# A change to a kernel

A Trainium2 kernel in raw Bass. Each change is traced through the code before it is run; then its result is given, and at the end why.

## The inputs

The reference program's inputs, by name, type and shape:

~~~text
L0_attn_hidden_states: float32 [8, 1024, 256]
L0_attn_cos: float32 [256, 16]
L0_attn_sin: float32 [256, 16]
L0_attn_wq: float32 [256, 256]
L0_attn_bq: float32 [256]
L0_attn_wk: float32 [256, 256]
L0_attn_wv: float32 [256, 256]
L0_attn_bv: float32 [256]
L0_attn_wo: float32 [256, 256]
L0_attn_bo: float32 [256]
L0_ffn_gate_w: float32 [16, 256]
L0_ffn_Wg: float32 [16, 512, 256]
L0_ffn_Wu: float32 [16, 512, 256]
L0_ffn_Wd: float32 [16, 256, 512]
L0_ffn_Ws_g: float32 [512, 256]
L0_ffn_Ws_u: float32 [512, 256]
L0_ffn_Ws_d: float32 [256, 512]
~~~

## The kernel

This version passes the check below. Parts that the changes do not touch are left out, as marked.

~~~python
import concourse.bass as bass
from concourse import mybir
from contextlib import ExitStack
F32 = mybir.dt.float32
BF16 = mybir.dt.bfloat16
# ... lines 6 to 11 stand in the diff
P = 128
QUAD = 32
EPS = 1e-5
NEWTON_STEPS = 3
RSQRT_MAGIC = float(0x5F3759DF)
D, F, E = 256, 512, 16
class Tally:
    def __init__(self, sem, base=0):
        self.sem, self.base, self.n = sem, base, 0
    def inc(self, instruction):
        instruction.then_inc(self.sem, 1)
        self.n += 1
    def wait(self, engine):
        engine.wait_ge(self.sem, self.base + self.n)
def rsqrt_step(nc, k, y, tmp, half, squares):
    if k == 0:
        return nc.vector.tensor_scalar(tmp, squares, 1.0 / D, EPS, ALU.mult, ALU.add)
    if k == 1:
        nc.vector.tensor_scalar(half, tmp, -0.5, None, ALU.mult)
        return nc.vector.tensor_scalar(y.bitcast(I32), tmp.bitcast(I32), 1, None, ALU.logical_shift_right)
    if k == 2:
        return nc.vector.tensor_scalar(y.bitcast(I32), y.bitcast(I32), -1.0, RSQRT_MAGIC, ALU.mult, ALU.add)
    if k % 3 == 0:
        return nc.vector.tensor_tensor(tmp, y, y, ALU.mult)
    if k % 3 == 1:
        return nc.vector.tensor_tensor(tmp, tmp, half, ALU.mult)
    return nc.vector.scalar_tensor_tensor(y, tmp, 1.5, y, ALU.add, ALU.mult)
RSQRT_STEPS = 3 + 3 * NEWTON_STEPS
def three(nc, out, hi, lo, stationary, moving, first, last):
    a_hi, a_lo = hi[0][stationary], lo[0][stationary]
    b_hi, b_lo = hi[1][moving], lo[1][moving]
    nc.tensor.matmul(out, a_hi, b_hi, start=first, stop=False)
    nc.tensor.matmul(out, a_hi, b_lo, start=False, stop=False)
    return nc.tensor.matmul(out, a_lo, b_hi, start=False, stop=last)
def attention(nc, d, ident, SC, B):
    H, NH, HD = 256, 16, 16
    T = 1024
    TT = T // P
    G = NH // 4
    KH = H // P
    STEPS = G * 2 * TT
    UNITS = 2 * G
    LEAD, LAG = 12, 2
    ROPE_TILES = 2
    ROT = 4
    RING = 3
    P_STEPS = 3
    LAST = B * STEPS
    CHECKS = 32 * UNITS * B
    TILES = (6, 7, 0, 1, 2, 3, 4, 5)
    BESIDE = {0: (-1, "aot", 0, 0), 1: (-1, "aot", 1, 0), 3: (0, "v", 7),
              5: (-1, "proj", 0), 7: (-1, "aot", 0, 1), 8: (-1, "aot", 1, 1), 9: (-1, "proj", 1),
              10: (-1, "proj", 2), 11: (-1, "proj", 3), 12: (-1, "proj", 4), 13: (-1, "proj", 5),
              16: (-1, "proj", 6), 18: (-1, "proj", 7), 19: (1, "xt", 0, 0),
              20: (1, "xt", 1, 0), 21: (1, "xt", 0, 1), 23: (1, "xt", 1, 1), 24: (1, "q", 6), 25: (1, "k", 6),
              26: (1, "q", 7), 27: (1, "k", 7), 28: (1, "q", 0), 29: (1, "k", 0), 31: (1, "q", 1),
              32: (1, "k", 1), 33: (1, "q", 2), 34: (1, "k", 2), 35: (1, "q", 3), 36: (1, "k", 3), 37: (-1, "x2t", 0, 0),
              39: (-1, "x2t", 1, 0), 40: (1, "q", 4), 41: (-1, "x2t", 0, 1), 42: (-1, "x2t", 1, 1),
              43: (1, "k", 4), 44: (1, "q", 5), 45: (1, "k", 5), 47: (-1, "lg", 0), 48: (-1, "lg", 1), 49: (-1, "lg", 2),
              50: (-1, "lg", 3),
              51: (1, "v", 0), 52: (1, "v", 1), 53: (1, "v", 2),
              55: (1, "v", 3), 58: (1, "v", 4), 59: (1, "v", 5), 60: (1, "v", 6),
              }
    FIRST = {61: (1, "v", 0), 52: (1, "v", 1), 53: (1, "v", 2), 55: (1, "v", 3),
             58: (1, "v", 4), 59: (1, "v", 5), 60: (1, "v", 6), }
    EARLY = (0, 1, 2, 3, 6, 7, 8, 9)
    LATE = (51, 53, 54, 55, 57, 58, 59, 62)
    def beside(V):
        b, S = V // STEPS, V % STEPS
# ... lines 81 to 99 left out
    assert len(PLACE) == len(ORDER)
# ... lines 101 to 106 left out
    with ctx:
        def sb(name, shape, dt):
            return ctx.enter_context(nc.sbuf_tensor("sb_" + name, shape, dt))
        def sem(name):
            return ctx.enter_context(nc.semaphore(name))
        WH = sb("WH", [P, KH, 4 * H], FR)
        WL = sb("WL", [P, KH, 4 * H], FR)
        gw = sb("gw", [P, KH, E], F32)
# ... lines 115 to 124 left out
        XH = sb("XH", [P, KH, T], FR)
        XL = sb("XL", [P, KH, T], FR)
        XT = sb("XT", [P, KH, T], F32)
# ... lines 128 to 140 left out
        LG = sb("LG", [P, TT, E], F32)
# ... lines 142 to 159 left out
        shifted = sb("shifted", [P, TT, E], F32)
# ... lines 161 to 214 left out
        def _(sp):
# ... lines 216 to 218 left out
            sp.dma_start(ident[:], d["ident"]).then_inc(ident_in, 16)
# ... lines 220 to 228 left out
            def load_next(b):
                sp.wait_ge(rot_done, done(("xt", b - 1, 1, 1)))
                sp.dma_start(XA[:], rows("x", b)).then_inc(xa_in, 16)
# ... lines 232 to 238 left out
            def store_turned(b):
                sp.wait_ge(rot_done, done(("x2t", b, KH - 1, 1)))
                sp.dma_start(d["xn2T"][bass.ds(b * H, H), :].rearrange("(k p) t -> p k t", p=P), XT[:]).then_inc(xt2_out, 16)
# ... lines 242 to 259 left out
            load_next(1)
# ... lines 261 to 263 left out
            for b in range(B):
# ... lines 265 to 272 left out
                if b + 2 < B:
                    load_next(b + 2)
# ... lines 275 to 297 left out
        def _(pool):
# ... lines 299 to 341 left out
            def split(item, hi, lo, ready):
# ... lines 343 to 345 left out
                own.inc(nc.gpsimd.tensor_copy(hi[:, h, c], XT[:, h, c]))
                own.wait(pool)
                nc.gpsimd.tensor_tensor(lo[:, h, c], XT[:, h, c], hi[:, h, c].bitcast(F32), ALU.subtract).then_inc(ready, 1)
# ... lines 349 to 434 left out
            def shift_logits(b):
# ... lines 436 to 438 left out
                nc.gpsimd.tensor_tensor(shifted[:], LG[:], top[:].unsqueeze(2).to_broadcast([P, TT, E]),
                                        ALU.subtract).then_inc(shifted_ready, 1)
            def scores(b):
                pool.wait_ge(total_ready, b + 1)
                nc.gpsimd.tensor_tensor(SC[:, :, b * E:b * E + E], powers[:],
                                        total[:].unsqueeze(2).to_broadcast([P, TT, E]), ALU.mult).then_inc(scored, 1)
# ... lines 445 to 454 left out
            for V in range(LAST):
# ... lines 456 to 461 left out
                for item in beside(V):
# ... lines 463 to 466 left out
                    elif item[0] == "xt":
                        split(item, XH, XL, xs_ready)
# ... lines 469 to 498 left out
        def _(dve):
# ... lines 500 to 521 left out
            def split(item, hi, lo, ready):
# ... lines 523 to 525 left out
                own.inc(nc.vector.tensor_copy(hi[:, h, c], XT[:, h, c]))
                own.wait(dve)
                nc.vector.tensor_tensor(lo[:, h, c], XT[:, h, c], hi[:, h, c].bitcast(F32), ALU.subtract).then_inc(ready, 1)
# ... lines 529 to 569 left out
            for n, (_, _, h, half) in enumerate(HEAD[:4]):
# ... lines 571 to 573 left out
                nc.vector.tensor_tensor(XL[:, h, c], XT[:, h, c], XH[:, h, c].bitcast(F32), ALU.subtract
# ... lines 575 to 644 left out
        def _(act):
            act.wait_ge(w_in, 64)
            nc.scalar.copy(WH[:], W_raw[:]).then_inc(wh_ready, 1)
            def empty(item):
                n = PLACE[item]
                R = rot[n % ROT]
# ... lines 651 to 657 left out
                elif kind in ("xt", "aot", "x2t"):
# ... lines 659 to 667 left out
                    if kind == "xt" and b == 0:
                        nc.scalar.copy(XH[:, h, 512 * half:512 * half + 512], R[:]).then_inc(first_high, 1)
                    out = nc.scalar.copy(XT[:, h, 512 * half:512 * half + 512], R[:])
                elif kind == "q":
# ... lines 672 to 675 left out
                    out = nc.scalar.copy(QS[n % 2][:], R[:, 0:H])
                elif kind == "k":
# ... lines 678 to 680 left out
                    out = nc.scalar.copy(KP[:, :, i, :, 0:HD], R[:, 0:H].rearrange("p (g j c) -> p g j c", j=4, c=HD))
                elif kind == "v":
# ... lines 683 to 685 left out
                    out = nc.scalar.copy(VA[b % 2][:, i, :, 0:HD], R[:, 0:H].rearrange("p (h c) -> p h c", c=HD))
                elif kind == "ot":
# ... lines 688 to 690 left out
                    out = nc.scalar.copy(AR[:], R[:].rearrange("p (a c) -> p a c", c=QUAD)[:, :, 0:HD + 1])
                elif kind == "bo":
                    out = nc.scalar.copy(PJ[0][:], R[:, 0:H])
                elif kind == "proj":
# ... lines 695 to 699 left out
                    out = nc.scalar.copy(PJ[i % 4][:], R[:, 0:H])
                elif kind == "lg":
# ... lines 702 to 704 left out
                    out = nc.scalar.copy(LG[:, 2 * n:2 * n + 2, :], R[:, 0:2 * E].rearrange("p (t e) -> p t e", e=E))
                out.then_inc(rot_done, 1)
            def evacuate(unit):
                act.wait_ge(pv_done, 8 * (unit + 1))
                nc.scalar.copy(OT[:], pv_bank[:]).then_inc(ot_ready, 1)
# ... lines 710 to 713 left out
            nc.scalar.activation(act_scratch[:], ident[:, 0:1], ACT.Exp)
# ... lines 715 to 731 left out
        def _(pe):
# ... lines 733 to 738 left out
            def turned(R, src, h, half):
                for m in range(4):
                    out = nc.tensor.transpose(R[:, P * m:P * m + P], src[:, 4 * half + m, P * h:P * h + P], ident[:])
                return out
            def fill(item):
                R = bank(item)
                kind = item[0]
                if kind == "xt":
                    _, b, h, half = item
                    pe.wait_ge(xn_ready[half], 2 * (b + 1))
                    out = turned(R, XA, h, half)
                elif kind == "aot":
                    _, b, h, half = item
                    pe.wait_ge(ao_ready, UNITS * b + UNITS - 1 + half)
                    out = turned(R, AO, h, half)
                elif kind == "x2t":
                    _, b, h, half = item
                    pe.wait_ge(xn2_ready[half], 2 * (b + 1))
                    out = turned(R, XN2, h, half)
                elif kind in ("q", "k", "v"):
# ... lines 759 to 763 left out
                    for h in range(KH):
                        out = three(nc, R[:, 0:H], (XH, WH), (XL, WL), (slice(None), h, slice(P * i, P * i + P)),
# ... lines 766 to 770 left out
                elif kind == "ot":
                    pe.wait_ge(ot_ready, UNITS * item[1] + item[2] + 1)
                    for m in range(4):
                        out = nc.tensor.transpose(R[:, P * m:P * m + P], OT[:, P * m:P * m + P], ident[:])
# ... lines 775 to 780 left out
                elif kind == "lg":
                    _, b, n = item
                    pe.wait_ge(rot_done, done(("x2t", b, 1, n // 2)))
                    for m in range(2):
                        i = 2 * n + m
                        for h in range(KH):
                            out = nc.tensor.matmul(R[:, E * m:E * m + E], XT[:, h, P * i:P * i + P], gw[:, h, :],
# ... lines 788 to 801 left out
            def score_turned(V, j):
# ... lines 803 to 806 left out
                R = bank(("ex", V, j))
                r = head(j)
                nc.tensor.matmul(R[:], KT[g][r, P * kt:P * kt + P], QT[g][r, 512 * qh:512 * qh + 512], start=True, stop=True,
                                 tile_position=(r.start, 0)).then_inc(rot_full, 1)
            def weigh_values(V):
                unit, kt = V // 8, V % 8
                b, g = unit // UNITS, unit % UNITS // 2
                if kt == 0 and unit:
                    pe.wait_ge(ot_ready, unit)
                pe.wait_ge(rot_done, done(("ex", V, 3)))
                for j in range(4):
                    out = nc.tensor.matmul(pv_bank[head(j), :], VA[b % 2][:, kt, 4 * g + j, :], PR[V % P_STEPS][:, j, :],
                                           start=(kt == 0), stop=(kt == TT - 1))
                out.then_inc(pv_done, 1)
            for item in HEAD:
                fill(item)
            for V in range(-LEAD, LAST):
                m = 4 * (V + LEAD)
                if m < CHECKS:
                    score_rows(m)
                    score_rows(m + 1)
                if V >= 0:
                    for j in range(2):
                        score_turned(V, j)
                if V >= LAG:
                    weigh_values(V - LAG)
                if m < CHECKS:
                    score_rows(m + 2)
                    score_rows(m + 3)
                if V >= 0:
                    for j in range(2, 4):
                        score_turned(V, j)
                for item in beside(V):
                    fill(item)
            for V in range(LAST - LAG, LAST):
                weigh_values(V)
            for item in TAIL:
                fill(item)
KD, KF = D // P, F // P
CAP = 128
def feed_forward(nc, d, ident, SC, B):
    T = 1024
    TT = T // P
    BE = B * E
    CT = 4
    N = CT * P
    RS, RE = B, E // 2
    KS, KE = 2, 4
    SHARED = RS * KS
    ROUNDS = CAP // 8
    THREES, TWOS = 4, 2
    STORED = 16 * RS
    ROWS = 16 * CT
    ctx = ExitStack()
    with ctx:
        def sb(name, shape, dt):
            return ctx.enter_context(nc.sbuf_tensor("ff_" + name, shape, dt))
        def sem(name):
            return ctx.enter_context(nc.semaphore("ff_" + name))
        shapes = [[P, KD, F], [P, KD, F], [P, KF, D]]
        W = [sb(f"W{i}", shape, F32) for i, shape in enumerate(shapes)]
        WH, WL = [[[sb(f"W{part}{q}{i}", shape, FR) for i, shape in enumerate(shapes)] for q in range(2)] for part in "HL"]
        XG = [sb(f"XG{c}", [P, CT, D], F32) for c in range(2)]
        XT = [x[:].rearrange("p t d -> p (t d)").rearrange("p (k n) -> p k n", k=KD) for x in XG]
        XH = [sb(f"XH{c}", [P, KD, N], FR) for c in range(2)]
        XL = [sb(f"XL{c}", [P, KD, N], FR) for c in range(2)]
        GL = [sb(f"GL{c}", [P, N], F32) for c in range(2)]
        HF = [sb(f"HF{c}", [P, N], F32) for c in range(2)]
        HH = [sb(f"HH{c}", [P, KF, N], FR) for c in range(2)]
# ... lines 876 to 881 stand in the diff
        indf = sb("indf", [BE, CAP], F32)
        row0 = sb("row0", [BE, 1], F32)
        v8 = sb("v8", [BE, 8], F32)
        i8 = sb("i8", [BE, 8], U32)
        dve_scratch = sb("dve_scratch", [P, 1], F32)
        taken_scores = sb("taken_scores", [P, B, E], F32)
        taken_rows = sb("taken_rows", [P, B, E], U32)
        rows_in = sb("rows_in", [P, B], U32)
        rows_out = sb("rows_out", [P, B], U32)
        WC = [sb(f"WC{q}", [P, B], F32) for q in range(2)]
        pool_scratch = sb("pool_scratch", [P, 1], F32)
        gu = [ctx.enter_context(nc.psum_tensor(f"ff_gu{i}", [P, 2, 512], F32)) for i in range(2)]
        turned = ctx.enter_context(nc.psum_tensor("ff_turned", [P, KD, 512], F32))
        y = ctx.enter_context(nc.psum_tensor("ff_y", [P, 2, 512], F32))
        row0_in = sem("row0_in")
        w_in = [sem(f"w_in{i}") for i in range(3)]
        wh_ready = sem("wh_ready")
        wl_ready = sem("wl_ready")
# ... lines 900 to 906 stand in the diff
        gelu_ready = sem("gelu_ready")
        hf_ready = sem("hf_ready")
        hh_ready = sem("hh_ready")
        hl_ready = sem("hl_ready")
        y_full = sem("y_full")
        ys_ready = sem("ys_ready")
        shared_out = [sem(f"shared_out{c}") for c in range(2)]
        scattered = [sem(f"scattered{c}") for c in range(2)]
        ic_ready = sem("ic_ready")
        oc_ready = sem("oc_ready")
        wc_ready = sem("wc_ready")
        settled = sem("settled")
        sct_full = sem("sct_full")
        sct_ready = sem("sct_ready")
        sel_ready = sem("sel_ready")
        sel_full = sem("sel_full")
        lists_ready = sem("lists_ready")
        own_sem = sem("own")
        block = ctx.enter_context(nc.Block())
        def groups(engine, body, R, upto=None, since=0):
            upto = R if upto is None else upto
            if since == 0:
                body(0, True, False)
                since = 1
            if min(upto, R - 1) > since:
                with engine.Fori(since, min(upto, R - 1)) as r:
                    body(r, False, False)
            if upto == R:
                body(R - 1, False, True)
        def known(n, least):
            return isinstance(n, int) and n < least
        class Chunk:
            def __init__(self, shared, r, k):
                self.shared, self.r, self.k, self.c = shared, r, k, k % 2
                self.n = KS * r + k if shared else SHARED + KE * r + k
                self.nth = r if shared else 2 * r + k // 2
                self.expert = None if shared else 2 * r + k // 2
                self.q = 1 if shared else k // 2 % 2
                self.turn = 0 if shared else self.expert + 1
                self.x_in = shared_in[self.c] if shared else gathered[self.c]
                self.x_count = (16 if shared else 16 * CT) * (self.nth + 1)
                self.ys_before = self.n if shared else SHARED + CT * (self.n - SHARED)
        def following(ch, last):
            if ch.shared:
                if ch.k < KS - 1:
                    return Chunk(True, ch.r, ch.k + 1)
                return Chunk(False, 0, 0) if last else Chunk(True, ch.r + 1, 0)
            if ch.k < KE - 1:
                return Chunk(False, ch.r, ch.k + 1)
            return None if last else Chunk(False, ch.r + 1, 0)
        def before(ch, first):
            if ch.shared:
                if ch.k:
                    return Chunk(True, ch.r, ch.k - 1)
                return None if first else Chunk(True, ch.r - 1, KS - 1)
# ... lines 962 to 967 stand in the diff
            if last and ch.k >= 2:
                return None
            return ch.expert + 1, 1 - ch.q
        def turn_of(e):
            return 0 if e is None else e + 1
        @block.sync
        def _(sp):
            def weights_at(e):
                if e is None:
                    return [d["SgT"], d["SuT"], d["SdT"]]
                return [d["WgT"][bass.ds(e * D, D), :], d["WuT"][bass.ds(e * D, D), :], d["WdT"][bass.ds(e * F, F), :]]
            def load_weights(e):
                for i, src in enumerate(weights_at(e)):
                    sp.dma_start(W[i][:], src.rearrange("(k p) n -> p k n", p=P)).then_inc(w_in[i], 16)
            def rows(name, n):
                return d[name][bass.ds(n * N, N), :].rearrange("(i p) h -> p i h", p=P)
            def load(r, k):
                n = r * KS + k
                if not known(n, 2):
                    sp.wait_ge(xl_ready, n - 1)
                sp.dma_start(XT[k % 2], d["xn2T"][bass.ds(r * D, D), N * k:N * k + N].rearrange("(k p) t -> p k t", p=P)
                             ).then_inc(shared_in[k % 2], 16)
            def load_x1(r, k):
                n = r * KS + k
                if not known(n, 2):
                    sp.wait_ge(ys_ready, n - 1)
                sp.dma_start(X1[k % 2][:], rows("out", n)).then_inc(x1_in[k % 2], 16)
            def store(r, k):
                n = r * KS + k
                sp.wait_ge(ys_ready, n + 1)
                sp.dma_start(rows("out", n), YS[k % 2][:]).then_inc(shared_out[k % 2], 16)
            load(0, 0)
            load_weights(None)
            sp.dma_start(row0[:], d["row0"][0:BE, :]).then_inc(row0_in, 16)
            load(0, 1)
# ... lines 1003 to 1008 stand in the diff
                        load(r + 1, k)
                    if not (first and k == 0):
# ... lines 1011 to 1026 stand in the diff
                if not isinstance(own.base, int) or own.base + own.n > 0:
                    own.wait(pool)
                own.inc(nc.gpsimd.tensor_tensor(pool_scratch[:], ident[:, 0:1], ident[:, 0:1], ALU.mult))
            def take_rows(to, e, own, taken):
                settle(own)
                nc.gpsimd.tensor_copy(to[:], taken_rows[:, :, bass.ds(e, 1)].rearrange("p b a -> p (b a)")
                                      ).then_inc(taken, 1)
                pool.wait_ge(taken, e + 1)
            def gather(ch, own):
                if ch.k % 2 == 0:
                    if not known(ch.expert, 1):
# ... lines 1038 to 1047 stand in the diff
                    nc.gpsimd.indirect_dma_start(
                        out=XG[ch.c][:, t, :], out_offset=None, in_=d["xn2"],
                        in_offset=bass.IndirectOffsetOnAxis(ap=rows_in[:, b:b + 1], axis=0)).then_inc(gathered[ch.c], 16)
            def scatter(ch, own):
                if ch.k % 2 == 0:
                    for c in range(2):
                        if known(ch.expert, 1):
                            pool.wait_ge(shared_out[c], STORED)
                        else:
                            pool.wait_ge(scattered[c], ROWS * ch.expert)
                    take_rows(rows_out, ch.expert, own, oc_ready)
                pool.wait_ge(ys_ready, ch.ys_before + CT)
                settle(own)
                for t in range(CT):
                    b = CT * (ch.k % 2) + t
                    nc.gpsimd.indirect_dma_start(
                        out=d["out"], out_offset=bass.IndirectOffsetOnAxis(ap=rows_out[:, b:b + 1], axis=0),
                        in_=YS[ch.c][:, t, :], in_offset=None, compute_op=ALU.add).then_inc(scattered[ch.c], 16)
            pool.wait_ge(lists_ready, 1)
            own = Tally(settled)
            gather(Chunk(False, 0, 0), own)
            gather(Chunk(False, 0, 1), own)
            HEAD = own.n
            PER = 2 * KE + 2 * (KE // 2)
            def group(r, first, last):
                own = Tally(settled, HEAD if first else HEAD + r * PER - 1)
                for k in range(KE):
                    if not (last and k >= KE - 2):
                        gather(Chunk(False, r if k < KE - 2 else r + 1, (k + 2) % KE), own)
                    if not (first and k == 0):
                        scatter(Chunk(False, r if k else r - 1, (k - 1) % KE), own)
            groups(pool, group, RE)
            own = Tally(settled, HEAD + RE * PER - 1 - 3)
            scatter(Chunk(False, RE - 1, KE - 1), own)
            for c in range(2):
                pool.wait_ge(scattered[c], ROWS * E)
        @block.scalar
        def _(act):
            def split_weights(e, q, i):
                act.wait_ge(w_in[i], 16 * (turn_of(e) + 1))
                nc.scalar.copy(WH[q][i][:], W[i][:]).then_inc(wh_ready, 1)
# ... lines 1089 to 1100 stand in the diff
            def high(ch, f):
                act.wait_ge(hf_ready, KF * ch.n + f + 1)
                nc.scalar.copy(HH[ch.c][:, f, :], HF[f % 2][:]).then_inc(hh_ready, 1)
            def chunk(ch, last):
                after = following(ch, last)
                coming = coming_expert(ch, last)
                gelu(ch, 0)
                gelu(ch, 1)
# ... lines 1109 to 1114 stand in the diff
                high(ch, 2)
                if coming and ch.k % 2 == 0:
                    if not known(ch.n, 1):
                        act.wait_ge(y_full, ch.n)
                    split_weights(*coming, 0)
                elif coming:
                    split_weights(*coming, 2)
                high(ch, 3)
                if coming and ch.k % 2 == 0:
                    split_weights(*coming, 1)
            split_weights(None, 1, 0)
            split_weights(None, 1, 1)
            split_tokens(Chunk(True, 0, 0))
            split_weights(None, 1, 2)
            groups(act, lambda r, first, last: [chunk(Chunk(True, r, k), last) for k in range(KS)], RS)
            groups(act, lambda r, first, last: [chunk(Chunk(False, r, k), last) for k in range(KE)], RE)
        @block.vector
        def _(dve):
            def split_weights(e, q, i):
                dve.wait_ge(wh_ready, 3 * turn_of(e) + i + 1)
                nc.vector.tensor_tensor(WL[q][i][:], W[i][:], WH[q][i][:].bitcast(F32),
                                        ALU.subtract).then_inc(wl_ready, 1)
            def take_scores(e, q):
                if not known(e, 2):
                    dve.wait_ge(ys_ready, SHARED + CT * 2 * (e - 1))
                nc.vector.tensor_copy(WC[q][:], taken_scores[:, :, bass.ds(e, 1)].rearrange("p b a -> p (b a)")
# ... lines 1141 to 1148 stand in the diff
                    dve.wait_ge(hl_ready, i - 1)
                dve.wait_ge(gelu_ready, i + 1)
                nc.vector.tensor_tensor(HF[f % 2][:], GL[f % 2][:], gu[f % 2][:, 1, 0:N], ALU.mult).then_inc(hf_ready, 1)
            def low(ch, f):
                dve.wait_ge(hh_ready, KF * ch.n + f + 1)
                nc.vector.tensor_tensor(HL[ch.c][:, f, :], HF[f % 2][:], HH[ch.c][:, f, :].bitcast(F32),
                                        ALU.subtract).then_inc(hl_ready, 1)
            def result(ch):
                dve.wait_ge(y_full, ch.n + 1)
                if ch.shared and not known(ch.n, 2):
                    dve.wait_ge(shared_out[ch.c], 16 * ch.nth)
                elif not ch.shared and known(ch.n, SHARED + 2):
                    dve.wait_ge(shared_out[ch.c], STORED)
                elif not ch.shared:
                    dve.wait_ge(scattered[ch.c], ROWS * ch.nth)
                yv = y[:].rearrange("p a (c n) -> p (a c) n", n=D)
                if ch.shared:
                    dve.wait_ge(x1_in[ch.c], 16 * (ch.nth + 1))
                    nc.vector.tensor_tensor(YS[ch.c][:], yv, X1[ch.c][:], ALU.add).then_inc(ys_ready, 1)
                else:
                    dve.wait_ge(wc_ready, ch.expert + 1)
                    for t in range(CT):
                        b = CT * (ch.k % 2) + t
                        nc.vector.tensor_scalar(YS[ch.c][:, t, :], yv[:, t, :], WC[ch.q][:, b:b + 1],
                                                None, ALU.mult).then_inc(ys_ready, 1)
            def select(s, part, own):
                own.wait(dve)
                if part == 0:
                    nc.vector.memset(dve_scratch[:], 0.0)
                    own.inc(nc.vector.max(v8[:], sct[:]))
                elif part == 1:
                    nc.vector.tensor_copy(vals[:, bass.ds(8 * s, 8)], v8[:])
                    own.inc(nc.vector.max_index(i8[:], v8[:], sct[:]))
                else:
                    nc.vector.tensor_copy(inds[:, bass.ds(8 * s, 8)], i8[:])
                    own.inc(nc.vector.match_replace(sct[:], v8[:], sct[:], -1.0))
            def chunk(ch, first, last, own=None, s=0, parts=range(0)):
                def choose(n, more=False):
                    for p in parts[n:] if more else parts[n:n + 1]:
                        select(s + p // 3, p % 3, own)
                after = following(ch, last)
                past = before(ch, first)
                coming = coming_expert(ch, last)
                product(ch, 0)
                product(ch, 1)
# ... lines 1194 to 1199 stand in the diff
                    result(past)
                product(ch, 2)
                low(ch, 1)
                product(ch, 3)
                low(ch, 2)
                if coming:
                    split_weights(*coming, 0 if ch.k % 2 == 0 else 2)
                if coming and ch.k % 2 == 1:
                    take_scores(*coming)
                low(ch, 3)
                if coming and ch.k % 2 == 0:
                    split_weights(*coming, 1)
                choose(2, True)
            split_weights(None, 1, 0)
            split_weights(None, 1, 1)
            split_tokens(Chunk(True, 0, 0))
            split_weights(None, 1, 2)
            dve.wait_ge(sct_full, 1)
            nc.vector.tensor_copy(sct[:], y[0:BE].rearrange("p a n -> p (a n)")).then_inc(sct_ready, 1)
            dve.wait_ge(sct_ready, 1)
            def three_rounds(r, first, last):
                own = Tally(own_sem, 9 * r)
                chunk(Chunk(True, r, 0), first, last, own, 3 * r, range(0, 5))
                chunk(Chunk(True, r, 1), False, last, own, 3 * r, range(5, 9))
            def two_rounds(r, first, last):
                s = 3 * THREES + 2 * (r - THREES)
                own = Tally(own_sem, 3 * s)
                chunk(Chunk(True, r, 0), False, last, own, s, range(0, 3))
                chunk(Chunk(True, r, 1), False, last, own, s, range(3, 6))
            def shared_group(r, first, last):
                for k in range(KS):
                    chunk(Chunk(True, r, k), first and k == 0, last)
            def group(r, first, last):
                for k in range(KE):
                    chunk(Chunk(False, r, k), first and k == 0, last)
            assert 3 * THREES + 2 * TWOS == ROUNDS
            groups(dve, three_rounds, RS, THREES)
            groups(dve, two_rounds, RS, THREES + TWOS, THREES)
            own = Tally(own_sem, 3 * ROUNDS)
            own.wait(dve)
            own.inc(nc.vector.tensor_copy(indf[:], inds[:]))
# ... lines 1241 to 1266 stand in the diff
                    pe.wait_ge(hf_ready, i - 1)
                for m in range(2):
                    for c in range(KD):
                        out = three(nc, gu[f % 2][:, m, 0:N], (WH[ch.q][m], XH[ch.c]), (WL[ch.q][m], XL[ch.c]),
                                    (slice(None), c, slice(P * f, P * f + P)), (slice(None), c, slice(None)),
                                    c == 0, c == KD - 1)
                out.then_inc(gu_full, 1)
            def need_weights(ch, i):
                if not ch.shared or known(ch.n, 1):
                    pe.wait_ge(wl_ready, 3 * ch.turn + i)
            def down(ch):
                pe.wait_ge(hl_ready, KF * (ch.n + 1))
                need_weights(ch, 3)
                if known(ch.n, 1):
                    pe.wait_ge(sct_ready, 1)
                else:
                    pe.wait_ge(ys_ready, ch.ys_before)
                for t in range(CT):
                    for f in range(KF):
                        out = three(nc, y[:, t // 2, D * (t % 2):D * (t % 2) + D], (HH[ch.c], WH[ch.q][2]), (HL[ch.c], WL[ch.q][2]),
                                    (slice(None), f, slice(P * t, P * t + P)), (slice(None), f, slice(None)),
# ... lines 1288 to 1302 stand in the diff
                up(ch, 3)
            for t in range(TT):
                out = nc.tensor.transpose(y[0:BE, t // 4, P * (t % 4):P * (t % 4) + P], SC[:, t, :], ident[:])
            out.then_inc(sct_full, 1)
            def shared_group(r, first, last):
                for k in range(KS):
                    chunk(Chunk(True, r, k), first and k == 0, last)
# ... lines 1310 to 1319 stand in the diff
def program(nc, d, B):
    d["xn2T"] = nc.dram_tensor("xn2T", (B * D, 1024), F32, kind="Internal").ap()
    with ExitStack() as ctx:
        SC = ctx.enter_context(nc.sbuf_tensor("gate_scores", [P, 1024 // P, B * E], F32))
        ident = ctx.enter_context(nc.sbuf_tensor("identity", [P, P], F32))
        attention(nc, d, ident, SC, B)
        feed_forward(nc, d, ident, SC, B)
def kernel(**inputs):
    import numpy as np
    import concourse.bacc as bacc
    from concourse.bass_utils import run_bass_kernel_spmd
    a = {n.split("_", 2)[2]: np.asarray(v) for n, v in inputs.items()}
    B, T, H = a["hidden_states"].shape
    arrays = {
        "x": a["hidden_states"].reshape(B * T, H),
        **{n: a[n] for n in ("cos", "sin", "wq", "bq", "wk", "wv", "bv", "wo", "bo")},
        "gwT": a["gate_w"].T,
        "WgT": a["Wg"].transpose(0, 2, 1).reshape(E * D, F), "WuT": a["Wu"].transpose(0, 2, 1).reshape(E * D, F),
        "WdT": a["Wd"].transpose(0, 2, 1).reshape(E * F, D),
        "SgT": a["Ws_g"].T, "SuT": a["Ws_u"].T, "SdT": a["Ws_d"].T,
        "ident": np.eye(P, dtype=np.float32),
        "row0": np.repeat(np.arange(B), E)[:, None].astype(np.float32) * np.float32(T),
    }
    arrays = {n: np.ascontiguousarray(v) for n, v in arrays.items()}
    nc = bacc.Bacc("TRN2", target_bir_lowering=False, num_devices=1)
    d = {n: nc.dram_tensor(n, v.shape, mybir.dt.from_np(v.dtype), kind="ExternalInput").ap() for n, v in arrays.items()}
    d["xn2"] = nc.dram_tensor("xn2", (B * T, H), F32, kind="Internal").ap()
    d["out"] = nc.dram_tensor("out", (B * T, H), F32, kind="ExternalOutput").ap()
    program(nc, d, B)
    r = run_bass_kernel_spmd(nc, [arrays], core_ids=[0])
    return r.results[0]["out"].reshape(B, T, H)
~~~

## The check

Each version is built for the chip and then run in the instruction-level simulator with its race detector on. The run must end, and the outputs must be finite and agree with the reference within bounds. A version can fail by a data race, a semaphore race, a deadlock, NaN or inf, wrong values, a read of memory that it has not written, or a refusal by the build. The simulator fills memory that was never written with NaN and refuses most reads of bytes that still belong to an earlier tile. The race detector takes semaphore waits and drains, with what follows from them, as order. Queue order serves between TensorE's matmuls and transposes, except in the row-tile case below; on another engine it does not order a compute instruction's write after an earlier compute instruction's read, whatever the distance. It also counts as data races, when nothing orders them, two engines on one PSUM bank and 32-partition quadrant, reads included; two matmuls from different row tiles of one tiling mode into one bank and quadrant; and two Pool instructions in which different Q7 cores both read or both write the same 16 partitions, the cores being counted from each operand's start partition. A wait on an engine's compute instruction covers its earlier compute instructions. Most reads of SBUF or PSUM bytes last written under another tensor's name are refused, padding included.

## Change 1, to the kernel above

~~~diff
--- before.py
+++ after.py
@@ -6,6 +6,7 @@
 FR = mybir.dt.float32r
 I32 = mybir.dt.int32
 U32 = mybir.dt.uint32
+U16 = mybir.dt.uint16
 ALU = mybir.AluOpType
 ACT = mybir.ActivationFunctionType
 AX = mybir.AxisListType
@@ -876,6 +877,8 @@
         HL = [sb(f"HL{c}", [P, KF, N], FR) for c in range(2)]
         YS = [sb(f"YS{c}", [P, CT, D], F32) for c in range(2)]
         X1 = [sb(f"X1{c}", [P, CT, D], F32) for c in range(2)]
+        halves = [sb(f"halves{c}", [P, 2, CT * D], U16) for c in range(2)]
+        turned_halves = [sb(f"turned_halves{c}", [P, 2, CT * KD, P], U16) for c in range(2)]
         sct = sb("sct", [BE, T], F32)
         vals = sb("vals", [BE, CAP], F32)
         inds = sb("inds", [BE, CAP], U32)
@@ -900,7 +903,9 @@
         shared_in = [sem(f"shared_in{c}") for c in range(2)]
         gathered = [sem(f"gathered{c}") for c in range(2)]
         x1_in = [sem(f"x1_in{c}") for c in range(2)]
-        turned_full = sem("turned_full")
+        halves_ready = sem("halves_ready")
+        halves_turned = [sem(f"halves_turned{c}") for c in range(2)]
+        joined = sem("joined")
         xh_ready = sem("xh_ready")
         xl_ready = sem("xl_ready")
         gu_full = sem("gu_full")
@@ -962,6 +967,13 @@
             if ch.k:
                 return Chunk(False, ch.r, ch.k - 1)
             return Chunk(True, RS - 1, KS - 1) if first else Chunk(False, ch.r - 1, KE - 1)
+        def second(ch, last):
+            n = ch.k + 2
+            if ch.shared:
+                return Chunk(False, 0, ch.k) if last else None
+            if n < KE:
+                return Chunk(False, ch.r, n)
+            return None if last else Chunk(False, ch.r + 1, n - KE)
         def coming_expert(ch, last):
             if ch.shared:
                 return (0, 0) if last else None
@@ -1003,6 +1015,13 @@
             load_x1(0, 0)
             sp.wait_ge(wl_ready, 3)
             load_weights(0)
+            def turn_halves(nth, c):
+                sp.wait_ge(halves_ready, 2 * nth + c + 1)
+                if not known(nth, 1):
+                    sp.wait_ge(joined, 2 * (nth - 1) + c + 1)
+                for h in range(2):
+                    sp.dma_start_transpose(turned_halves[c][:, h].bitcast(BF16), halves[c][:, h].bitcast(BF16)
+                                           ).then_inc(halves_turned[c], 16)
             def shared_group(r, first, last):
                 for k in range(KS):
                     if not last:
@@ -1011,16 +1030,20 @@
                         store(r if k else r - 1, (k - 1) % KS)
                     if not (last and k == KS - 1):
                         load_x1(r if k < KS - 1 else r + 1, (k + 1) % KS)
+                    if last:
+                        turn_halves(0, k)
             groups(sp, shared_group, RS)
-            store(RS - 1, KS - 1)
             def load_next(e):
                 sp.wait_ge(wl_ready, 3 * (turn_of(e) + 1))
                 load_weights(e + 1)
+            load_next(0)
+            store(RS - 1, KS - 1)
             for c in range(2):
-                sp.wait_ge(gathered[c], ROWS)
-            load_next(0)
-            with sp.Fori(1, E - 1) as e:
+                turn_halves(1, c)
+            for e in range(1, E - 1):
                 load_next(e)
+                for c in range(2):
+                    turn_halves(e + 1, c)
         @block.gpsimd
         def _(pool):
             def settle(own):
@@ -1038,10 +1061,7 @@
                         for c in range(2):
                             pool.wait_ge(gathered[c], ROWS * ch.expert)
                     take_rows(rows_in, ch.expert, own, ic_ready)
-                if known(ch.n, SHARED + 2):
-                    pool.wait_ge(xl_ready, ch.n - 1)
-                else:
-                    pool.wait_ge(turned_full, ch.n - SHARED - 1)
+                pool.wait_ge(xl_ready, ch.n - 1)
                 settle(own)
                 for t in range(CT):
                     b = CT * (ch.k % 2) + t
@@ -1089,12 +1109,17 @@
             def split_tokens(ch):
                 if ch.shared:
                     act.wait_ge(ch.x_in, ch.x_count)
-                    if not known(ch.n, 2):
-                        act.wait_ge(gu_full, KF * (ch.n - 1))
-                    nc.scalar.copy(XH[ch.c][:], XT[ch.c]).then_inc(xh_ready, 1)
                 else:
-                    act.wait_ge(turned_full, ch.n - SHARED + 1)
-                    nc.scalar.copy(XH[ch.c][:], turned[:, :, 0:N]).then_inc(xh_ready, 1)
+                    act.wait_ge(joined, ch.n - SHARED + 1)
+                if not known(ch.n, 2):
+                    act.wait_ge(gu_full, KF * (ch.n - 1))
+                nc.scalar.copy(XH[ch.c][:], XT[ch.c]).then_inc(xh_ready, 1)
+            def take_apart(ch):
+                act.wait_ge(ch.x_in, ch.x_count)
+                if not known(ch.nth, 1):
+                    act.wait_ge(halves_turned[ch.c], 32 * ch.nth)
+                words = XG[ch.c][:].rearrange("p t d -> p (t d)").bitcast(U16).rearrange("p (d h) -> p h d", h=2)
+                nc.scalar.copy(halves[ch.c][:], words).then_inc(halves_ready, 1)
             def gelu(ch, f):
                 act.wait_ge(gu_full, KF * ch.n + f + 1)
                 nc.scalar.activation(GL[f % 2][:], gu[f % 2][:, 0, 0:N], ACT.Gelu).then_inc(gelu_ready, 1)
@@ -1109,6 +1134,8 @@
                 high(ch, 0)
                 if after:
                     split_tokens(after)
+                if second(ch, last):
+                    take_apart(second(ch, last))
                 gelu(ch, 2)
                 high(ch, 1)
                 gelu(ch, 3)
@@ -1141,8 +1168,14 @@
                                       ).then_inc(wc_ready, 1)
             def split_tokens(ch):
                 dve.wait_ge(xh_ready, ch.n + 1)
-                nc.vector.tensor_tensor(XL[ch.c][:], XT[ch.c] if ch.shared else turned[:, :, 0:N],
+                nc.vector.tensor_tensor(XL[ch.c][:], XT[ch.c],
                                         XH[ch.c][:].bitcast(F32), ALU.subtract).then_inc(xl_ready, 1)
+            def put_together(ch):
+                dve.wait_ge(halves_turned[ch.c], 32 * (ch.nth + 1))
+                words = XT[ch.c].rearrange("p k n -> p (k n)").bitcast(U16).rearrange("p (k t n h) -> p h k t n", k=KD, t=CT, h=2)
+                for h in range(2):
+                    out = nc.vector.tensor_copy(words[:, h], turned_halves[ch.c][:, h].rearrange("p (t k) n -> p k t n", k=KD))
+                out.then_inc(joined, 1)
             def product(ch, f):
                 i = KF * ch.n + f
                 if not known(i, 2):
@@ -1194,6 +1227,8 @@
                 low(ch, 0)
                 choose(0)
                 choose(1)
+                if after and not after.shared:
+                    put_together(after)
                 if after:
                     split_tokens(after)
                 if past:
@@ -1241,26 +1276,18 @@
             own.wait(dve)
             dve.wait_ge(row0_in, 16)
             nc.vector.tensor_scalar(indf[:], indf[:], row0[:], None, ALU.add).then_inc(sel_ready, 1)
-            groups(dve, shared_group, RS, RS - 1, THREES + TWOS)
+            assert THREES + TWOS == RS - 2
+            chunk(Chunk(True, RS - 2, 0), False, False)
             dve.wait_ge(sel_full, 1)
             own.inc(nc.vector.tensor_copy(taken_scores[:].rearrange("p b e -> p (b e)"), turned[:, 0, 0:BE]))
             nc.vector.tensor_copy(taken_rows[:].rearrange("p b e -> p (b e)"), turned[:, 1, 0:BE]).then_inc(lists_ready, 1)
             own.wait(dve)
+            chunk(Chunk(True, RS - 2, 1), False, False)
             shared_group(RS - 1, False, True)
             groups(dve, group, RE)
             result(Chunk(False, RE - 1, KE - 1))
         @block.tensor
         def _(pe):
-            def turn_tokens(ch):
-                pe.wait_ge(ch.x_in, ch.x_count)
-                if known(ch.n, SHARED + 1):
-                    pe.wait_ge(lists_ready, 1)
-                else:
-                    pe.wait_ge(xl_ready, ch.n)
-                for c in range(KD):
-                    for t in range(CT):
-                        out = nc.tensor.transpose(turned[:, c, P * t:P * t + P], XG[ch.c][:, t, P * c:P * c + P], ident[:])
-                out.then_inc(turned_full, 1)
             def up(ch, f):
                 i = KF * ch.n + f
                 if not known(i, 2):
@@ -1288,15 +1315,12 @@
                                     f == 0, f == KF - 1)
                 out.then_inc(y_full, 1)
             def chunk(ch, first, last):
-                after = following(ch, last)
                 past = before(ch, first)
                 if ch.k % 2 == 0:
                     need_weights(ch, 2)
                 pe.wait_ge(xl_ready, ch.n + 1)
                 up(ch, 0)
                 up(ch, 1)
-                if after and not after.shared:
-                    turn_tokens(after)
                 if past:
                     down(past)
                 up(ch, 2)
@@ -1310,10 +1334,12 @@
             def group(r, first, last):
                 for k in range(KE):
                     chunk(Chunk(False, r, k), first and k == 0, last)
-            groups(pe, shared_group, RS, RS - 1)
+            groups(pe, shared_group, RS, RS - 2)
+            chunk(Chunk(True, RS - 2, 0), False, False)
             pe.wait_ge(sel_ready, 1)
             nc.tensor.transpose(turned[:, 0, 0:BE], vals[:], ident[0:BE, 0:BE])
             nc.tensor.transpose(turned[:, 1, 0:BE], indf[:], ident[0:BE, 0:BE]).then_inc(sel_full, 1)
+            chunk(Chunk(True, RS - 2, 1), False, False)
             shared_group(RS - 1, False, True)
             groups(pe, group, RE)
             down(Chunk(False, RE - 1, KE - 1))
~~~

### Trace

1. The hunks in order.
   - Dtype U16 is added.
   - `halves` and `turned_halves` are two SBUF pairs, 4 KiB per partition each.
   - `turned_full` gives way to `halves_ready`, `halves_turned[2]` and `joined`.
   - `second(ch, last)` names the routed chunk two ahead.
   - SP gains `turn_halves` (two DMA transposes), loses the waits on `gathered`, moves `load_next(0)` before the last store, and unrolls the loop.
   - Pool's `gather` waits on `xl_ready` for every chunk.
   - ACT: `split_tokens` reads `XT[ch.c]` for routed chunks, and `take_apart` is added.
   - DVE: `split_tokens` reads `XT`, `put_together` is added, and the list selection moves one chunk earlier.
   - PE: `turn_tokens` goes, and the two selection transposes move between chunks 12 and 13.

2. Constants. `assert THREES + TWOS == RS - 2` gives B = RS = 8, so SHARED = 16. Routed chunks are n = 16..47, with `nth` 0..15 and c = n % 2. Feed-forward SBUF is about 167 KiB per partition with the new 16 KiB and the 4.5 KiB of scores and identity. About 208 KiB is usable, so space closes.

3. Does the layout survive? `XG` holds [token, t, d] as 1024 words.
   - `"p (d h) -> p h d"` puts half h of word 256t+128k+p at `halves[token, h, 256t+128k+p]`.
   - Each transpose takes [128, 1024] to [128, 8, 128]. Block j = 2t+k then holds `turned_halves[p, h, 2t+k, n]` = half h of token n of tile t, feature 128k+p.
   - `put_together` reads it as `"p (t k) n -> p k t n"` and writes u16 position ((k·4+t)·128+n)·2+h, which is word k·512+128t+n of `XT`.
   - The removed code wrote `turned[:, c, P*t:...]` with the same meaning. The element counts are 1024 on both sides of each `put_together` copy. Values close.

4. Are the operands legal?
   - The transposes are issued from SP (HWDGE), use a 2-byte dtype, have 128 partitions (a multiple of 16), write to SBUF, cast nothing and accumulate nothing. That meets the constraints in the Trainium skill's page "DMA: Bandwidth & Descriptors".
   - ScalarE and VectorE compute in fp32, and every uint16 value is exact there, so the bits survive.
   - The bf16 view of low halves can hold NaN patterns, but only the DMA sees that view; every compute read is U16. Whether the simulator tests finiteness inside a DMA is not shown. This is a residual risk.
   - Dest and source of the DVE copies have at most three free dims, in SBUF.

5. Do two transposing streams overlap? All transposes are on SP. Pool's indirect DMAs pass no transpose. One stream only, so that warning does not bite.

6. Counts of `halves_ready`. ACT in chunk 14 takes apart 16, in 15 takes 17, in 16 takes 18, and in 45 takes 47. `second` returns None in the last group for k = 2, 3. SP turns (0,0), (0,1), (1,0), (1,1), then (e+1, c) for e = 1..14, which is 32 turns. The wait `2 * nth + c + 1` is 1..32 in the same order. It closes.

7. Reuse of `halves[c]`. `take_apart` for nth ≥ 1 waits `halves_turned[ch.c]` ≥ 32·nth, so both transposes of the previous turn have landed. `nth` 0 has no earlier reader. Two DMAs share the semaphore, but every wait is for the full 32 per turn, and the next pair is issued only after `halves_ready`, hence after ACT's wait. No partial count can meet a wait.

8. Reuse of `turned_halves[c]`. SP waits `joined` ≥ 2(nth-1)+c+1, which is the `put_together` two chunks earlier. The increment sits on the h = 1 copy and covers h = 0. It closes.

9. `XG[c]` itself, chunk 18.
   - The gather waits `xl_ready` ≥ 17, so the split of chunk 16 is complete on DVE; that followed `xh_ready` 17, hence ACT's read of `XT`.
   - ACT waits `gathered[0]` ≥ 128 before `take_apart`.
   - DVE writes `XT` after `halves_turned[0]` ≥ 64, which follows `halves_ready` and so the ACT read.
   - ACT then reads after `joined` ≥ 3.
   - DVE's own read in `split_tokens` follows `xh_ready` 19, which follows ACT's `joined` wait, so the same-engine read after write has a semaphore chain.
   - The two u16 copies interleave but touch disjoint bytes.
   - For chunk 16, `xl_ready` ≥ 15 clears chunk 14, the last SP load on c = 0.

10. `XH` and `XL` for routed chunks. The removed order through PE is replaced by `act.wait_ge(gu_full, KF * (ch.n - 1))`, which completes the matmuls of chunk n-2. DVE writes `XL` after `xh_ready`, so it inherits this.

11. Does moving selection break anything? DVE runs chunks 0..11 with 24 + 12 = 36 slots, two rounds or three per group: 4·9 + 2·6 = 48 parts, 16 rounds. It writes `indf`, then runs chunk 12. PE runs 0..11 and 12, waits `sel_ready`, and transposes into banks of `turned`. DVE waits `sel_full` after its chunk 12. Neither side of chunk 12 needs chunk 13. With `turn_tokens` gone, nothing else touches `turned` afterwards. `own.wait(dve)` still follows the `taken_scores` copy. `vals` and `indf` are not rewritten later.

12. Deadlock at the change-over. ACT chunk 14 blocks on gather 16, which needs `lists_ready` (before DVE chunk 13) and `xl_ready` 15 (in DVE chunk 13). Both come earlier. SP runs `store(6,1)`, `load_x1(7,1)` and `turn_halves(0,0)` before `store(7,0)`. DVE chunk 15 calls `put_together(16)` before `result(14)`, and `store(7,0)` waits on that result. The turn is ahead of that store, so no cycle. `turn_halves(0,1)` needs ACT chunk 15, whose gather 17 needs `xl_ready` 16 (DVE chunk 14). `load_next(0)` needs `wl_ready` 6, met at the end of DVE chunk 15. `store(7,1)` needs `result(15)` in DVE chunk 16, after `put_together(17)`, already turned.

13. Middle trip, e = 5. `load_next(5)` waits `wl_ready` 21, met in DVE chunk 25. The next turn is for chunk 28, used in DVE chunk 27. ACT needs weights 6 in chunk 26. Before `load_next(5)`, SP finished turn (5,1) for chunk 27, taken apart in ACT chunk 25. Pool before gather 28 has scatter 24, which needs `result(24)` in DVE chunk 25, while ACT blocks on gather 28 in chunk 26. All point backward. Last trip: e = 14 loads weights 15 and turns 46 and 47; it closes.

14. Removed SP waits on `gathered` protected no buffer that `load_weights` writes: `W` is guarded by `wl_ready`. Pool's `settle` calls are unchanged in number, so `PER` holds.

15. Weighing. No data race, cycle or wrong index was found. The riskiest new access is DVE's write of `XT[c]` over the gathered rows in place, closed by `dve.wait_ge(halves_turned[ch.c], 32 * (ch.nth + 1))`. What remains is how builder and simulator treat the three-dimensional transposing DMA and its bf16 view. The forecast is a pass.

Verdict before the run: it passes the check (chance of passing: 77 in 100).

### Result

The version produced NaN or inf.

~~~text
NonfiniteError: ff_halves0 has 534 nan elements, 0.40740966796875%
~~~

## Trying a fix

Step 4 found it as a residual risk. 534 elements at 0.40740966796875% make 131072, one [128, 1024] plane of `halves[0]`; arbitrary low halves viewed as bf16 give about 0.39% NaN. The repair must move the same bits under an integer view, which has no NaN.

~~~diff
--- before.py
+++ after.py
@@ -1021,5 +1021,5 @@
                     sp.wait_ge(joined, 2 * (nth - 1) + c + 1)
                 for h in range(2):
-                    sp.dma_start_transpose(turned_halves[c][:, h].bitcast(BF16), halves[c][:, h].bitcast(BF16)
+                    sp.dma_start_transpose(turned_halves[c][:, h], halves[c][:, h]
                                            ).then_inc(halves_turned[c], 16)
             def shared_group(r, first, last):
~~~

Both sides of each transpose stay uint16, two bytes wide, so shapes, bits, counts and space are unchanged and no float pattern is left to test. The new risk is a refusal: the Trainium skill's page "DMA: Bandwidth & Descriptors" names bf16 and fp16 as the two-byte types of the ucode path. A race behind the first message is also possible, though the counts close. Chance of passing: 73 in 100.

The patched version passed the check.

The pass confirms that the bf16 view set off the message and that the check accepts uint16 operands in this transpose; the patched version was not run on a chip. The patch moves the same bytes with the same waits, so it quiets the check on a float reading that nothing computes with. It gives up no overlap and no part of the change.

## Why change 1 failed

The deciding rule comes from the message: the simulator tests the source of this DMA in the dtype that the operand declares. A high half of a finite word keeps its sign and full exponent, so it cannot be NaN, and the failing plane is likely h = 0. Before the change PE transposed `XG` as whole fp32 words. The Trainium skill's page "DMA: Bandwidth & Descriptors" describes the X-bar transpose as reordering data, so likely only the checker objects; chip not run.

The trace in hindsight. Step 4 reached the place and left it open: "The bf16 view of low halves can hold NaN patterns, but only the DMA sees that view". It counted no patterns and called it "a residual risk". Step 15 then forecast a pass over it.

The check names "NaN or inf" as a failure with no exemption for DMA operands. NaN patterns were practically certain for ordinary fp32 data, at about 500 per low plane. Only the simulator's treatment of them was uncertain, and it deserved more weight than the 77 allowed.

The ordering and buffer steps fit the pass of the patched version, which leaves those lines unchanged.

To carry over. When a change moves raw bits, such as halves of fp32 words, through a DMA, check the dtype that each operand declares. Arbitrary 16-bit patterns viewed as bf16 are NaN in about 0.39 % of elements, and this simulator refused them in a transposing DMA though no arithmetic reads that view.
